# A change to a kernel

A Trainium2 kernel in Tile. Each change is traced through the code before it is run; then its result is given, and at the end why.

## The inputs

The reference program's inputs, by name, type and shape:

~~~text
x: float32 [16, 128, 512]
ctx_2048: float32 [16, 128, 512]
L0_xattn_Wq: float32 [128, 128]
L0_xattn_bq: float32 [128]
L0_xattn_Wk: float32 [128, 128]
L0_xattn_bk: float32 [128]
L0_xattn_Wv: float32 [128, 128]
L0_xattn_bv: float32 [128]
L0_xattn_Wo: float32 [128, 128]
L0_xattn_bo: float32 [128]
L0_ffn_gate_w: float32 [32, 512]
L0_ffn_w_gate_proj: float32 [32, 192, 512]
L0_ffn_w_up_proj: float32 [32, 192, 512]
L0_ffn_w_down_proj: float32 [32, 512, 192]
~~~

## The kernel

This version passes the check below.

~~~python
from contextlib import ExitStack
import numpy as np
import concourse.bass as bass
import concourse.tile as tile
from concourse import mybir
from concourse.masks import make_identity
from concourse._compat import with_exitstack
F32 = mybir.dt.float32
AF = mybir.ActivationFunctionType
ALU = mybir.AluOpType
AX = mybir.AxisListType
PSUM = bass.MemoryType.PSUM
P = 128
B, C, T = 16, 128, 512
HEADS, HD = 8, 16
NG, HPG = 2, 4
SLOT = 32
NT = T // P
E, I, TOPK = 32, 192, 8
NPAIR = E // 2
NC3 = 2 * I // P
NK = T // P
GB = 4
NGRP = B // GB
EPS = 1e-5
VW = HPG * (P + HD)
LOWEST = -3.0e38
@with_exitstack
def kernel_body(
    ctx: ExitStack,
    tc: tile.TileContext,
    x: bass.AP,
    c: bass.AP,
    wqk: bass.AP,
    bqk: bass.AP,
    wvo: bass.AP,
    bv: bass.AP,
    bo: bass.AP,
    rope: bass.AP,
    gate: bass.AP,
    wg: bass.AP,
    wu: bass.AP,
    wd: bass.AP,
    out: bass.AP,
):
    nc = tc.nc
    const = ctx.enter_context(tc.tile_pool(name="const", bufs=1))
    wpool = ctx.enter_context(tc.tile_pool(name="weights", bufs=2))
    xs = [const.tile([P, T], F32, tag=f"x{b}", name=f"x{b}") for b in range(B)]
    xnT = [const.tile([P, NK, GB * P], F32, tag=f"xnT{g}", name=f"xnT{g}") for g in range(NGRP)]
    mw = [const.tile([P, E], F32, tag=f"mw{b}", name=f"mw{b}") for b in range(B)]
    ident = const.tile([P, P], F32, tag="ident", name="ident")
    make_identity(nc, ident)
    eps = const.tile([P, 1], F32, tag="eps", name="eps")
    nc.vector.memset(eps, EPS)
    for b in range(GB):
        nc.sync.dma_start(xs[b], x[b])
    wqk_sb = const.tile([P, 2, 2, NG, P], F32, tag="wqk", name="wqk_sb")
    nc.sync.dma_start(wqk_sb, wqk)
    bqk_sb = const.tile([P, 2, 2, NG], F32, tag="bqk", name="bqk_sb")
    nc.sync.dma_start(bqk_sb, bqk)
    rope_sb = const.tile([P, 2, T], F32, tag="rope", name="rope_sb")
    nc.sync.dma_start(rope_sb, rope)
    wvo_sb = const.tile([P, 2, C], F32, tag="wvo", name="wvo_sb")
    nc.sync.dma_start(wvo_sb, wvo)
    bv_sb = const.tile([P, NT, C], F32, tag="bv", name="bv_sb")
    nc.sync.dma_start(bv_sb, bv)
    bo_sb = const.tile([P, 1], F32, tag="bo", name="bo_sb")
    nc.sync.dma_start(bo_sb, bo)
    gate_sb = const.tile([P, NK, E], F32, tag="gate", name="gate_sb")
    def load_pair(p):
        wg_sb = wpool.tile([P, NK, 2 * I], F32, tag="wg", name=f"wg{p}")
        wu_sb = wpool.tile([P, NK, 2 * I], F32, tag="wu", name=f"wu{p}")
        wd_sb = wpool.tile([P, NC3, T], F32, tag="wd", name=f"wd{p}")
        nc.sync.dma_start(wg_sb, wg[p])
        nc.sync.dma_start(wu_sb, wu[p])
        nc.sync.dma_start(wd_sb, wd[p])
        return wg_sb, wu_sb, wd_sb
    with ExitStack() as actx:
        keep = actx.enter_context(tc.tile_pool(name="keep", bufs=1))
        io = actx.enter_context(tc.tile_pool(name="io", bufs=2))
        qk = actx.enter_context(tc.tile_pool(name="qk", bufs=2))
        pp = actx.enter_context(tc.tile_pool(name="pp", bufs=3))
        small = actx.enter_context(tc.tile_pool(name="small", bufs=4))
        ps_s = actx.enter_context(tc.tile_pool(name="ps_s", bufs=2, space=PSUM))
        ps_m = actx.enter_context(tc.tile_pool(name="ps_m", bufs=4, space=PSUM))
        vpads = []
        for i in range(2):
            vp = keep.tile([P, NT, NG, VW], F32, tag=f"vpad{i}", name=f"vpad{i}")
            nc.gpsimd.memset(vp, 0.0)
            for sc in range(NT):
                nc.gpsimd.memset(
                    vp[:, sc].rearrange("p g (j w) -> p g j w", w=P + HD)[:, :, :, 64 : 64 + HD], 1.0
                )
            vpads.append(vp)
        maxes = []
        for i in range(2):
            mc = keep.tile([P, NT, HPG, SLOT], F32, tag=f"maxes{i}", name=f"maxes{i}")
            nc.gpsimd.memset(mc, 0.0)
            maxes.append(mc)
        def norm_stats(grp, which):
            mv = small.tile([P, GB, 2], F32, tag=f"mv{which}", name=f"mv{which}_{grp}", bufs=2)
            for i in range(GB):
                st = small.tile([P, 6], F32, tag="bnst", name=f"st{which}_{grp}_{i}")
                nc.vector.bn_stats(st, xs[grp * GB + i])
                nc.vector.bn_aggr(mv[:, i, :], st)
            std = small.tile([P, GB], F32, tag="std", name=f"std{which}_{grp}", bufs=2)
            nc.scalar.activation(std, mv[:, :, 1], AF.Sqrt, bias=eps, scale=1.0)
            rstd = small.tile([P, GB], F32, tag=f"rstd{which}", name=f"rstd{which}_{grp}", bufs=2)
            nc.vector.reciprocal(rstd, std)
            return mv, rstd
        def normed(b, stats, which):
            mv, rstd = stats
            i = b % GB
            xn = io.tile([P, T], F32, tag="xn", name=f"xn{which}_{b}")
            nc.vector.tensor_scalar(
                xn, xs[b], mv[:, i, 0:1], rstd[:, i : i + 1], ALU.subtract, ALU.mult
            )
            return xn
        def values(b, cb):
            ps = ps_m.tile([P, T], F32, tag="m", name=f"psv_{b}")
            for sc in range(NT):
                nc.tensor.matmul(
                    ps[:, sc * C : (sc + 1) * C],
                    cb[:, sc * P : (sc + 1) * P],
                    wvo_sb[:, 0, :],
                    start=True,
                    stop=True,
                )
            v3 = ps.rearrange("p (s g j w) -> p s g j w", s=NT, g=NG, j=HPG)
            b3 = bv_sb.rearrange("p s (g j w) -> p s g j w", g=NG, j=HPG)
            for g in range(NG):
                nc.vector.tensor_tensor(
                    vpads[b % 2][:, :, g, :].rearrange("p s (j w) -> p s j w", w=P + HD)[:, :, :, 0:HD],
                    v3[:, :, g],
                    b3[:, :, g],
                    ALU.add,
                )
        def project(b, g, side, src):
            parts = []
            for var in range(2):
                ps = ps_m.tile([P, T], F32, tag="m", name=f"psp_{b}_{g}_{side}_{var}")
                nc.tensor.matmul(ps, wqk_sb[:, side, var, g, :], src, start=True, stop=True)
                t = qk.tile([P, T], F32, tag=f"part{var}", name=f"part_{b}_{g}_{side}_{var}")
                nc.vector.scalar_tensor_tensor(
                    t, ps, bqk_sb[:, side, var, g : g + 1], rope_sb[:, var, :], ALU.add, ALU.mult
                )
                parts.append(t)
            r = qk.tile([P, T], F32, tag=f"qk{side}", name=f"qk_{b}_{g}_{side}")
            nc.gpsimd.tensor_tensor(r, parts[0], parts[1], ALU.add)
            return r
        def unit_maxes(b, g, q, k):
            mc = maxes[g]
            for tt in range(NT):
                for jp in range(HPG // 2):
                    s = ps_s.tile([P, 2, T], F32, tag="s", name=f"s1_{b}_{g}_{tt}_{jp}")
                    for i in range(2):
                        rows = slice((2 * jp + i) * SLOT, (2 * jp + i + 1) * SLOT)
                        nc.tensor.matmul(
                            s[:, i, :], q[rows, tt * P : (tt + 1) * P], k[rows, :], start=True, stop=True
                        )
                    nc.vector.tensor_reduce(mc[:, tt, 2 * jp : 2 * jp + 2, HD], s, AX.X, ALU.max)
                    yield
            ps = ps_m.tile([P, T], F32, tag="m", name=f"psmx_{b}_{g}")
            for tt in range(NT):
                nc.tensor.transpose(
                    ps[:, tt * P : (tt + 1) * P], mc[:, tt].rearrange("p j w -> p (j w)"), ident
                )
            qa = qk.tile([P, T], F32, tag="qa", name=f"qa_{b}_{g}")
            nc.vector.tensor_tensor(qa, q, ps, ALU.subtract)
            return qa
        def unit_attend(b, g, qa, k, oT):
            av = ps_m.tile([P, T], F32, tag="m", name=f"av_{b}_{g}")
            pend = None
            def weigh(sc, jp, pr):
                for i in range(2):
                    j = 2 * jp + i
                    nc.tensor.matmul(
                        av,
                        vpads[b % 2][:, sc, g, j * P : (j + 1) * P],
                        pr[:, i, :],
                        start=(sc == 0 and jp == 1 and i == 0),
                        stop=(sc == NT - 1 and jp == 0 and i == 1),
                    )
            for sc in range(NT):
                for jp in reversed(range(HPG // 2)):
                    s = ps_s.tile([P, 2, T], F32, tag="s", name=f"s2_{b}_{g}_{sc}_{jp}")
                    for i in range(2):
                        rows = slice((2 * jp + i) * SLOT, (2 * jp + i + 1) * SLOT)
                        nc.tensor.matmul(
                            s[:, i, :], k[rows, sc * P : (sc + 1) * P], qa[rows, :], start=True, stop=True
                        )
                    pr = pp.tile([P, 2, T], F32, tag="p", name=f"p_{b}_{g}_{sc}_{jp}")
                    nc.scalar.activation(pr, s, AF.Exp, scale=HD**-0.5)
                    if pend is not None:
                        weigh(*pend)
                    pend = (sc, jp, pr)
                    yield
            weigh(*pend)
            r = io.tile([64, T], F32, tag="rden", name=f"rden_{b}_{g}")
            nc.vector.reciprocal(r, av[64:128, :])
            nc.vector.tensor_tensor(oT[g * 64 : (g + 1) * 64, :], av[0:64, :], r, ALU.mult)
        def project_out(b, oT):
            ps = ps_m.tile([P, T], F32, tag="m", name=f"pso_{b}")
            nc.tensor.matmul(ps, wvo_sb[:, 1, :], oT, start=True, stop=True)
            nc.vector.scalar_tensor_tensor(xs[b], ps, bo_sb[:, 0:1], xs[b], ALU.add, ALU.add)
        def route(b, stats):
            grp, i = divmod(b, GB)
            xn = normed(b, stats, 2)
            ps = ps_m.tile([P, T], F32, tag="m", name=f"pst_{b}")
            for kk in range(NK):
                nc.tensor.transpose(
                    ps[:, kk * P : (kk + 1) * P], xn[:, kk * P : (kk + 1) * P], ident
                )
            nc.scalar.copy(
                xnT[grp][:, :, i * P : (i + 1) * P], ps.rearrange("p (k t) -> p k t", k=NK)
            )
            pl = ps_m.tile([P, T], F32, tag="m", name=f"psl_{b}")
            for kk in range(NK):
                nc.tensor.matmul(
                    pl[:, 0:E],
                    xnT[grp][:, kk, i * P : (i + 1) * P],
                    gate_sb[:, kk, :],
                    start=(kk == 0),
                    stop=(kk == NK - 1),
                )
            lg = small.tile([P, E], F32, tag="lg", name=f"lg_{b}")
            nc.vector.tensor_copy(lg, pl[:, 0:E])
            top = small.tile([P, TOPK], F32, tag="top", name=f"top_{b}")
            nc.vector.max(top, lg)
            rest = small.tile([P, E], F32, tag="rest", name=f"rest_{b}")
            nc.vector.match_replace(rest, top, lg, LOWEST)
            chosen = small.tile([P, E], F32, tag="chosen", name=f"chosen_{b}")
            nc.vector.tensor_tensor(chosen, lg, rest, ALU.not_equal)
            ntop = small.tile([P, 1], F32, tag="ntop", name=f"ntop_{b}")
            nc.vector.tensor_scalar_mul(ntop, top[:, 0:1], -1.0)
            ex = small.tile([P, E], F32, tag="ex", name=f"ex_{b}")
            nc.scalar.activation(ex, lg, AF.Exp, bias=ntop, scale=1.0)
            num = small.tile([P, E], F32, tag="num", name=f"num_{b}")
            nc.vector.tensor_tensor(num, ex, chosen, ALU.mult)
            den = small.tile([P, 1], F32, tag="den", name=f"den_{b}")
            nc.vector.tensor_reduce(den, num, AX.X, ALU.add)
            rden = small.tile([P, 1], F32, tag="rd", name=f"rd_{b}")
            nc.vector.reciprocal(rden, den)
            nc.vector.tensor_scalar_mul(mw[b], num, rden)
        stats1 = norm_stats(0, 1)
        pend = None
        oTs = {}
        def finish(unit):
            b, g, qa, k = unit
            if g == 0:
                oTs[b] = io.tile([P, T], F32, tag="oT", name=f"oT_{b}")
            yield from unit_attend(b, g, qa, k, oTs[b])
            if g == NG - 1:
                project_out(b, oTs.pop(b))
                if b % GB == GB - 1:
                    grp = b // GB
                    stats2 = norm_stats(grp, 2)
                    for bb in range(grp * GB, (grp + 1) * GB):
                        route(bb, stats2)
        for b in range(B):
            if b == 0:
                nc.sync.dma_start(gate_sb, gate)
            cb = io.tile([P, T], F32, tag="ctx", name=f"ctx_{b}", bufs=3)
            nc.sync.dma_start(cb, c[b])
            if b + GB < B:
                nc.sync.dma_start(xs[b + GB], x[b + GB])
            if b == GB - 1:
                pairs = [load_pair(0), load_pair(1)]
            if b % GB == 0 and b:
                stats1 = norm_stats(b // GB, 1)
            xn = normed(b, stats1, 1)
            values(b, cb)
            for g in range(NG):
                q = project(b, g, 0, xn)
                k = project(b, g, 1, cb)
                last = finish(pend) if pend is not None else iter(())
                ahead = unit_maxes(b, g, q, k)
                while True:
                    try:
                        next(ahead)
                    except StopIteration as done:
                        pend = (b, g, done.value, k)
                        break
                    next(last, None)
                for _ in last:
                    pass
        for _ in finish(pend):
            pass
    hp = ctx.enter_context(tc.tile_pool(name="h", bufs=3))
    sp = ctx.enter_context(tc.tile_pool(name="silu", bufs=3))
    ps_g = ctx.enter_context(tc.tile_pool(name="ps_g", bufs=2, space=PSUM))
    ps_o = ctx.enter_context(tc.tile_pool(name="ps_o", bufs=2, space=PSUM))
    def up(p, grp, w):
        wg_sb, wu_sb, _ = w
        h = hp.tile([P, NC3, GB * P], F32, tag="h", name=f"h_{p}_{grp}")
        for ch in range(NC3):
            cols = slice(ch * P, (ch + 1) * P)
            both = []
            for what, wt in (("g", wg_sb), ("u", wu_sb)):
                ps = ps_g.tile([P, GB * P], F32, tag=what, name=f"ps{what}_{p}_{grp}_{ch}")
                for kk in range(NK):
                    nc.tensor.matmul(
                        ps, wt[:, kk, cols], xnT[grp][:, kk, :], start=(kk == 0), stop=(kk == NK - 1)
                    )
                both.append(ps)
            sl = sp.tile([P, GB * P], F32, tag="sl", name=f"sl_{p}_{grp}_{ch}")
            nc.scalar.activation(sl, both[0], AF.Silu)
            nc.vector.tensor_tensor(h[:, ch, :], both[1], sl, ALU.mult)
        return h
    def down(p, grp, w, h):
        wd_sb = w[2]
        for i in range(GB):
            b = grp * GB + i
            toks = slice(i * P, (i + 1) * P)
            ya = ps_o.tile([P, T], F32, tag="ya", name=f"ya_{p}_{b}")
            yb = ps_o.tile([P, T], F32, tag="yb", name=f"yb_{p}_{b}")
            nc.tensor.matmul(ya, h[:, 0, toks], wd_sb[:, 0, :], start=True, stop=False)
            nc.tensor.matmul(ya, h[0:64, 1, toks], wd_sb[0:64, 1, :], start=False, stop=True)
            nc.tensor.matmul(yb, h[64:128, 1, toks], wd_sb[64:128, 1, :], start=True, stop=False)
            nc.tensor.matmul(yb, h[:, 2, toks], wd_sb[:, 2, :], start=False, stop=True)
            for y, e in ((ya, 2 * p), (yb, 2 * p + 1)):
                nc.vector.scalar_tensor_tensor(
                    xs[b], y, mw[b][:, e : e + 1], xs[b], ALU.mult, ALU.add
                )
            if p == NPAIR - 1:
                nc.sync.dma_start(out[b], xs[b])
    pend = None
    for p in range(NPAIR):
        w = pairs[p] if p < 2 else load_pair(p)
        for grp in range(NGRP):
            h = up(p, grp, w)
            if pend is not None:
                down(*pend)
            pend = (p, grp, w, h)
    down(*pend)
def _slots(w):
    w = np.asarray(w)
    heads = w.reshape((NG, HPG, HD) + w.shape[1:])
    swapped = np.concatenate([heads[:, :, HD // 2 :], heads[:, :, : HD // 2]], axis=2)
    r = np.zeros((2, NG, HPG, SLOT) + w.shape[1:], w.dtype)
    r[0, :, :, :HD] = heads
    r[1, :, :, :HD] = swapped
    return r.reshape((2, NG, P) + w.shape[1:])
def _rope():
    f32 = np.float32
    inv = f32(1.0) / np.power(f32(10000.0), np.arange(0, HD, 2, dtype=f32) / f32(HD))
    f = np.arange(T, dtype=f32)[None, :] * inv.astype(f32)[:, None]
    r = np.zeros((HPG, SLOT, 2, T), f32)
    half = HD // 2
    r[:, :half, 0] = r[:, half:HD, 0] = np.cos(f)
    r[:, :half, 1] = -np.sin(f)
    r[:, half:HD, 1] = np.sin(f)
    r[:, HD, 0] = 1.0
    return r.reshape(P, 2, T)
def kernel(**inputs):
    import concourse.bacc as _bacc
    from concourse.bass_utils import run_bass_kernel_spmd as _run
    a = {k: np.asarray(v) for k, v in inputs.items()}
    wqk = np.stack([_slots(a["L0_xattn_Wq"]), _slots(a["L0_xattn_Wk"])])
    bqk = np.stack([_slots(a["L0_xattn_bq"]), _slots(a["L0_xattn_bk"])])
    bqk.reshape(2, 2, NG, HPG, SLOT)[1, 0, :, :, HD] = 1.0
    gu = {
        n: a[f"L0_ffn_w_{n}_proj"].reshape(NPAIR, 2 * I, NK, P).transpose(0, 3, 2, 1)
        for n in ("gate", "up")
    }
    arrays = {
        "x": a["x"],
        "c": a["ctx_2048"],
        "wqk": wqk.transpose(4, 0, 1, 2, 3),
        "bqk": bqk.transpose(3, 0, 1, 2),
        "wvo": np.stack([a["L0_xattn_Wv"], a["L0_xattn_Wo"]]).transpose(2, 0, 1),
        "bv": np.broadcast_to(a["L0_xattn_bv"], (P, NT, C)),
        "bo": a["L0_xattn_bo"].reshape(C, 1),
        "rope": _rope(),
        "gate": a["L0_ffn_gate_w"].reshape(E, NK, P).transpose(2, 1, 0),
        "wg": gu["gate"],
        "wu": gu["up"],
        "wd": a["L0_ffn_w_down_proj"].transpose(0, 2, 1).reshape(NPAIR, NC3, P, T).transpose(0, 2, 1, 3),
    }
    nc = _bacc.Bacc("TRN2", target_bir_lowering=False, num_devices=1)
    sent, args = {}, []
    for name, v in arrays.items():
        sent[f"in_{name}_dram"] = v = np.ascontiguousarray(v)
        args.append(
            nc.dram_tensor(f"in_{name}_dram", v.shape, mybir.dt.from_np(v.dtype), kind="ExternalInput").ap()
        )
    args.append(nc.dram_tensor("out_dram", (B, C, T), F32, kind="ExternalOutput").ap())
    with tile.TileContext(nc) as tc:
        kernel_body(tc, *args)
    r = _run(nc, [sent], core_ids=[0])
    return r.results[0]["out_dram"]
~~~

## The check

Each version is built for the chip and then run in the instruction-level simulator with its race detector on. The run must end, and the outputs must be finite and agree with the reference within bounds. A version can fail by a data race, a semaphore race, a deadlock, NaN or inf, wrong values, a read of memory that it has not written, or a refusal by the build. The simulator fills memory that was never written with NaN and refuses most reads of bytes that still belong to an earlier tile. Tile gives a tile its slot at its first write; tiles of one tag take their slots in the order in which the code first writes them, while other ready work may be reordered; a deadlock over slots is found when the kernel is built. The race detector takes semaphore waits and drains, with what follows from them, as order. Queue order serves between TensorE's matmuls and transposes, except in the row-tile case below; on another engine it does not order a compute instruction's write after an earlier compute instruction's read, whatever the distance. It also counts as data races, when nothing orders them, two engines on one PSUM bank and 32-partition quadrant, reads included; two matmuls from different row tiles of one tiling mode into one bank and quadrant; and two Pool instructions in which different Q7 cores both read or both write the same 16 partitions, the cores being counted from each operand's start partition. A wait on an engine's compute instruction covers its earlier compute instructions. Most reads of SBUF or PSUM bytes last written under another tensor's name are refused, padding included.

## Change 1, to the kernel above

~~~diff
--- before.py
+++ after.py
@@ -6,6 +6,7 @@
 from concourse.masks import make_identity
 from concourse._compat import with_exitstack
 F32 = mybir.dt.float32
+I32 = mybir.dt.int32
 AF = mybir.ActivationFunctionType
 ALU = mybir.AluOpType
 AX = mybir.AxisListType
@@ -17,11 +18,17 @@
 SLOT = 32
 NT = T // P
 E, I, TOPK = 32, 192, 8
-NPAIR = E // 2
-NC3 = 2 * I // P
+IR = I - P
 NK = T // P
 GB = 4
 NGRP = B // GB
+CAP = 576
+HALF = CAP // 2
+NB = CAP // 32
+NM = -(-CAP // P)
+NSLOT = E * CAP
+ZROWS = 9
+FAR = float(1 << 20)
 EPS = 1e-5
 VW = HPG * (P + HD)
 LOWEST = -3.0e38
@@ -38,17 +45,24 @@
     bo: bass.AP,
     rope: bass.AP,
     gate: bass.AP,
-    wg: bass.AP,
-    wu: bass.AP,
+    route_c: bass.AP,
+    wgu: bass.AP,
     wd: bass.AP,
     out: bass.AP,
 ):
     nc = tc.nc
     const = ctx.enter_context(tc.tile_pool(name="const", bufs=1))
-    wpool = ctx.enter_context(tc.tile_pool(name="weights", bufs=2))
+    wpool = ctx.enter_context(tc.tile_pool(name="weights", bufs=3))
+    dram = ctx.enter_context(tc.tile_pool(name="dram", bufs=1, space=bass.MemoryType.DRAM))
+    xall = dram.tile([B * P, T], F32, tag="xall", name="xall")
+    xslot = dram.tile([NSLOT, T], F32, tag="xslot", name="xslot")
+    yslot = dram.tile([NSLOT, T], F32, tag="yslot", name="yslot")
     xs = [const.tile([P, T], F32, tag=f"x{b}", name=f"x{b}") for b in range(B)]
-    xnT = [const.tile([P, NK, GB * P], F32, tag=f"xnT{g}", name=f"xnT{g}") for g in range(NGRP)]
-    mw = [const.tile([P, E], F32, tag=f"mw{b}", name=f"mw{b}") for b in range(B)]
+    slots = [const.tile([P, TOPK], I32, tag=f"slot{b}", name=f"slot{b}") for b in range(B)]
+    w8 = [const.tile([P, TOPK], F32, tag=f"w8_{b}", name=f"w8_{b}") for b in range(B)]
+    wover = const.tile([P, B, E], F32, tag="wover", name="wover")
+    taken = [const.tile([P, E], F32, tag=f"taken{i}", name=f"taken{i}") for i in range(2)]
+    nc.vector.memset(taken[0], 0.0)
     ident = const.tile([P, P], F32, tag="ident", name="ident")
     make_identity(nc, ident)
     eps = const.tile([P, 1], F32, tag="eps", name="eps")
@@ -68,14 +82,13 @@
     bo_sb = const.tile([P, 1], F32, tag="bo", name="bo_sb")
     nc.sync.dma_start(bo_sb, bo)
     gate_sb = const.tile([P, NK, E], F32, tag="gate", name="gate_sb")
-    def load_pair(p):
-        wg_sb = wpool.tile([P, NK, 2 * I], F32, tag="wg", name=f"wg{p}")
-        wu_sb = wpool.tile([P, NK, 2 * I], F32, tag="wu", name=f"wu{p}")
-        wd_sb = wpool.tile([P, NC3, T], F32, tag="wd", name=f"wd{p}")
-        nc.sync.dma_start(wg_sb, wg[p])
-        nc.sync.dma_start(wu_sb, wu[p])
-        nc.sync.dma_start(wd_sb, wd[p])
-        return wg_sb, wu_sb, wd_sb
+    route_sb = const.tile([P, 2 * P + E], F32, tag="route", name="route_sb")
+    def load_expert(e, name):
+        wgu_sb = wpool.tile([P, NK, 2 * I], F32, tag="wgu", name=f"wgu{name}")
+        wd_sb = wpool.tile([P, 2, T], F32, tag="wd", name=f"wd{name}")
+        nc.sync.dma_start(wgu_sb, wgu[e])
+        nc.sync.dma_start(wd_sb, wd[e])
+        return wgu_sb, wd_sb
     with ExitStack() as actx:
         keep = actx.enter_context(tc.tile_pool(name="keep", bufs=1))
         io = actx.enter_context(tc.tile_pool(name="io", bufs=2))
@@ -93,6 +106,12 @@
                     vp[:, sc].rearrange("p g (j w) -> p g j w", w=P + HD)[:, :, :, 64 : 64 + HD], 1.0
                 )
             vpads.append(vp)
+        zeros = keep.tile([P, ZROWS * T], F32, tag="zeros", name="zeros")
+        nc.gpsimd.memset(zeros, 0.0)
+        for r in range(0, NSLOT, P * ZROWS):
+            nc.scalar.dma_start(
+                xslot[r : r + P * ZROWS, :].rearrange("(p r) t -> p (r t)", r=ZROWS), zeros
+            )
         maxes = []
         for i in range(2):
             mc = keep.tile([P, NT, HPG, SLOT], F32, tag=f"maxes{i}", name=f"maxes{i}")
@@ -205,24 +224,19 @@
             nc.tensor.matmul(ps, wvo_sb[:, 1, :], oT, start=True, stop=True)
             nc.vector.scalar_tensor_tensor(xs[b], ps, bo_sb[:, 0:1], xs[b], ALU.add, ALU.add)
         def route(b, stats):
-            grp, i = divmod(b, GB)
             xn = normed(b, stats, 2)
+            nc.sync.dma_start(xall[b * P : (b + 1) * P, :], xn)
             ps = ps_m.tile([P, T], F32, tag="m", name=f"pst_{b}")
             for kk in range(NK):
                 nc.tensor.transpose(
                     ps[:, kk * P : (kk + 1) * P], xn[:, kk * P : (kk + 1) * P], ident
                 )
-            nc.scalar.copy(
-                xnT[grp][:, :, i * P : (i + 1) * P], ps.rearrange("p (k t) -> p k t", k=NK)
-            )
+            xt = io.tile([P, NK, P], F32, tag="xt", name=f"xt_{b}")
+            nc.scalar.copy(xt, ps.rearrange("p (k t) -> p k t", k=NK))
             pl = ps_m.tile([P, T], F32, tag="m", name=f"psl_{b}")
             for kk in range(NK):
                 nc.tensor.matmul(
-                    pl[:, 0:E],
-                    xnT[grp][:, kk, i * P : (i + 1) * P],
-                    gate_sb[:, kk, :],
-                    start=(kk == 0),
-                    stop=(kk == NK - 1),
+                    pl[:, 0:E], xt[:, kk, :], gate_sb[:, kk, :], start=(kk == 0), stop=(kk == NK - 1)
                 )
             lg = small.tile([P, E], F32, tag="lg", name=f"lg_{b}")
             nc.vector.tensor_copy(lg, pl[:, 0:E])
@@ -232,6 +246,31 @@
             nc.vector.match_replace(rest, top, lg, LOWEST)
             chosen = small.tile([P, E], F32, tag="chosen", name=f"chosen_{b}")
             nc.vector.tensor_tensor(chosen, lg, rest, ALU.not_equal)
+            pr = ps_m.tile([P, T], F32, tag="m", name=f"psr_{b}")
+            nc.tensor.matmul(pr[:, 0:E], route_sb[:, 0:P], chosen, start=True, stop=False)
+            nc.tensor.matmul(pr[:, 0:E], route_sb[:, P : 2 * P], taken[b % 2], start=False, stop=True)
+            nc.vector.tensor_tensor(taken[(b + 1) % 2], taken[b % 2], chosen, ALU.add)
+            fits = small.tile([P, E], F32, tag="fits", name=f"fits_{b}")
+            nc.vector.scalar_tensor_tensor(fits, pr[:, 0:E], float(CAP), chosen, ALU.is_lt, ALU.mult)
+            key = small.tile([P, E], F32, tag="key", name=f"key_{b}")
+            nc.vector.tensor_tensor(key, pr[:, 0:E], route_sb[:, 2 * P : 2 * P + E], ALU.add)
+            nc.vector.tensor_tensor(key, key, fits, ALU.mult)
+            key8 = small.tile([P, TOPK], F32, tag="key8", name=f"key8_{b}")
+            nc.vector.max(key8, key)
+            far = small.tile([P, TOPK], F32, tag="far", name=f"far_{b}")
+            nc.vector.tensor_scalar(far, key8, 0.0, FAR, ALU.is_equal, ALU.mult)
+            nc.vector.scalar_tensor_tensor(slots[b], key8, -1.0, far, ALU.add, ALU.add)
+            for k in range(TOPK):
+                put = nc.gpsimd.indirect_dma_start(
+                    out=xslot,
+                    out_offset=bass.IndirectOffsetOnAxis(ap=slots[b][:, k : k + 1], axis=0),
+                    in_=xn,
+                    in_offset=None,
+                    bounds_check=NSLOT - 1,
+                    oob_is_err=False,
+                )
+                tc.declare_no_dep(put.ins, group="puts", reason="no slot is given twice")
+                tc.add_to_no_dep_group("puts", put.ins)
             ntop = small.tile([P, 1], F32, tag="ntop", name=f"ntop_{b}")
             nc.vector.tensor_scalar_mul(ntop, top[:, 0:1], -1.0)
             ex = small.tile([P, E], F32, tag="ex", name=f"ex_{b}")
@@ -242,7 +281,20 @@
             nc.vector.tensor_reduce(den, num, AX.X, ALU.add)
             rden = small.tile([P, 1], F32, tag="rd", name=f"rd_{b}")
             nc.vector.reciprocal(rden, den)
-            nc.vector.tensor_scalar_mul(mw[b], num, rden)
+            w = small.tile([P, E], F32, tag="w", name=f"w_{b}")
+            nc.vector.tensor_scalar_mul(w, num, rden)
+            wf = small.tile([P, E], F32, tag="wf", name=f"wf_{b}")
+            nc.vector.tensor_tensor(wf, w, fits, ALU.mult)
+            nc.vector.tensor_tensor(wover[:, b, :], w, wf, ALU.subtract)
+            same = small.tile([P, TOPK, E], F32, tag="same", name=f"same_{b}", bufs=2)
+            nc.vector.tensor_tensor(
+                same,
+                key.unsqueeze(1).to_broadcast([P, TOPK, E]),
+                key8.unsqueeze(2).to_broadcast([P, TOPK, E]),
+                ALU.is_equal,
+            )
+            nc.vector.tensor_tensor(same, same, wf.unsqueeze(1).to_broadcast([P, TOPK, E]), ALU.mult)
+            nc.vector.tensor_reduce(w8[b], same, AX.X, ALU.add)
         stats1 = norm_stats(0, 1)
         pend = None
         oTs = {}
@@ -261,12 +313,13 @@
         for b in range(B):
             if b == 0:
                 nc.sync.dma_start(gate_sb, gate)
+                nc.sync.dma_start(route_sb, route_c)
             cb = io.tile([P, T], F32, tag="ctx", name=f"ctx_{b}", bufs=3)
             nc.sync.dma_start(cb, c[b])
             if b + GB < B:
                 nc.sync.dma_start(xs[b + GB], x[b + GB])
             if b == GB - 1:
-                pairs = [load_pair(0), load_pair(1)]
+                ready = [load_expert(e, e) for e in range(3)]
             if b % GB == 0 and b:
                 stats1 = norm_stats(b // GB, 1)
             xn = normed(b, stats1, 1)
@@ -287,53 +340,135 @@
                     pass
         for _ in finish(pend):
             pass
-    hp = ctx.enter_context(tc.tile_pool(name="h", bufs=3))
+    xp = ctx.enter_context(tc.tile_pool(name="xp", bufs=2))
+    hp = ctx.enter_context(tc.tile_pool(name="h", bufs=2))
     sp = ctx.enter_context(tc.tile_pool(name="silu", bufs=3))
-    ps_g = ctx.enter_context(tc.tile_pool(name="ps_g", bufs=2, space=PSUM))
+    gp = ctx.enter_context(tc.tile_pool(name="gather", bufs=8))
+    ps_u = ctx.enter_context(tc.tile_pool(name="ps_u", bufs=2, space=PSUM))
     ps_o = ctx.enter_context(tc.tile_pool(name="ps_o", bufs=2, space=PSUM))
-    def up(p, grp, w):
-        wg_sb, wu_sb, _ = w
-        h = hp.tile([P, NC3, GB * P], F32, tag="h", name=f"h_{p}_{grp}")
-        for ch in range(NC3):
-            cols = slice(ch * P, (ch + 1) * P)
-            both = []
-            for what, wt in (("g", wg_sb), ("u", wu_sb)):
-                ps = ps_g.tile([P, GB * P], F32, tag=what, name=f"ps{what}_{p}_{grp}_{ch}")
+    pf = ps_o.tile([P, T], F32, tag="y", name="ps_count")
+    nc.tensor.matmul(pf[:, 0:E], route_sb[:, P : 2 * P], taken[B % 2], start=True, stop=True)
+    most = const.tile([P, 1], F32, tag="most", name="most")
+    nc.vector.tensor_reduce(most, pf[:, 0:E], AX.X, ALU.max)
+    over = const.tile([P, 1], I32, tag="over", name="over")
+    nc.vector.tensor_scalar(over, most, float(CAP), None, ALU.is_gt)
+    def turned(rows, n, name):
+        xg = xp.tile([P, CAP // 32, P], F32, tag="xg", name=f"xg{name}")
+        xt = xp.tile([P, NK, CAP], F32, tag="xt", name=f"xt{name}")
+        for a in range(4):
+            nc.sync.dma_start(
+                xg[32 * a : 32 * (a + 1), 0 : n // 32, :],
+                rows[:, a * P : (a + 1) * P].rearrange("(b j) q -> j b q", j=32),
+            )
+        nc.vector.transpose(
+            xt[:, :, 0:n].rearrange("p c (b j) -> p b c j", j=32),
+            xg[:, 0 : n // 32, :].rearrange("p b (c i) -> p b c i", i=32),
+        )
+        return xt
+    def expert(w, xt, n, name, emit):
+        wgu_sb, wd_sb = w
+        half = n // 2
+        h1 = hp.tile([P, CAP], F32, tag="h1", name=f"h1_{name}")
+        h2 = hp.tile([P, CAP], F32, tag="h2", name=f"h2_{name}")
+        for hf in range(2):
+            cols = slice(hf * half, (hf + 1) * half)
+            ps = []
+            for ch in range(3):
+                p = ps_u.tile([P, T], F32, tag=f"u{ch}", name=f"psu_{name}_{hf}_{ch}")
                 for kk in range(NK):
                     nc.tensor.matmul(
-                        ps, wt[:, kk, cols], xnT[grp][:, kk, :], start=(kk == 0), stop=(kk == NK - 1)
+                        p[:, 0:half],
+                        wgu_sb[:, kk, ch * P : (ch + 1) * P],
+                        xt[:, kk, cols],
+                        start=(kk == 0),
+                        stop=(kk == NK - 1),
                     )
-                both.append(ps)
-            sl = sp.tile([P, GB * P], F32, tag="sl", name=f"sl_{p}_{grp}_{ch}")
-            nc.scalar.activation(sl, both[0], AF.Silu)
-            nc.vector.tensor_tensor(h[:, ch, :], both[1], sl, ALU.mult)
-        return h
-    def down(p, grp, w, h):
-        wd_sb = w[2]
-        for i in range(GB):
-            b = grp * GB + i
-            toks = slice(i * P, (i + 1) * P)
-            ya = ps_o.tile([P, T], F32, tag="ya", name=f"ya_{p}_{b}")
-            yb = ps_o.tile([P, T], F32, tag="yb", name=f"yb_{p}_{b}")
-            nc.tensor.matmul(ya, h[:, 0, toks], wd_sb[:, 0, :], start=True, stop=False)
-            nc.tensor.matmul(ya, h[0:64, 1, toks], wd_sb[0:64, 1, :], start=False, stop=True)
-            nc.tensor.matmul(yb, h[64:128, 1, toks], wd_sb[64:128, 1, :], start=True, stop=False)
-            nc.tensor.matmul(yb, h[:, 2, toks], wd_sb[:, 2, :], start=False, stop=True)
-            for y, e in ((ya, 2 * p), (yb, 2 * p + 1)):
+                ps.append(p)
+            s1 = sp.tile([P, HALF], F32, tag="s1", name=f"s1_{name}_{hf}")
+            nc.scalar.activation(s1[:, 0:half], ps[0][:, 0:half], AF.Silu)
+            nc.vector.tensor_tensor(h1[:, cols], ps[1][:, 0:half], s1[:, 0:half], ALU.mult)
+            s2 = sp.tile([P, HALF], F32, tag="s2", name=f"s2_{name}_{hf}")
+            nc.scalar.activation(s2[IR:P, 0:half], ps[2][0:IR, 0:half], AF.Silu)
+            lo = hf * half
+            while lo < (hf + 1) * half:
+                hi = min((lo // P + 1) * P, (hf + 1) * half)
+                to = IR * (lo // P % 2)
+                at = slice(lo - hf * half, hi - hf * half)
+                nc.vector.tensor_tensor(
+                    h2[to : to + IR, lo:hi], ps[2][IR:P, at], s2[IR:P, at], ALU.mult
+                )
+                lo = hi
+        for m0 in range(0, -(-n // P), 2):
+            ys = []
+            for m in range(m0, min(m0 + 2, -(-n // P))):
+                k = min(P, n - m * P)
+                y = ps_o.tile([P, T], F32, tag="y", name=f"psy_{name}_{m}")
+                nc.tensor.matmul(
+                    y[0:k, :], h1[:, m * P : m * P + k], wd_sb[:, 0, :], start=True, stop=False
+                )
+                ys.append((m, k, y))
+            for m, k, y in ys:
+                to = IR * (m % 2)
+                nc.tensor.matmul(
+                    y[0:k, :],
+                    h2[to : to + IR, m * P : m * P + k],
+                    wd_sb[to : to + IR, 1, :],
+                    start=False,
+                    stop=True,
+                )
+            for m, k, y in ys:
+                emit(m, k, y)
+    for e in range(E):
+        w = ready[e] if e < 3 else load_expert(e, e)
+        xt = turned(xslot[e * CAP : (e + 1) * CAP, :], CAP, f"_{e}")
+        yb = hp.tile([P, NM, T], F32, tag="yb", name=f"yb_{e}")
+        def keep_rows(m, k, y):
+            if m % 2:
+                nc.vector.tensor_copy(yb[0:k, m, :], y[0:k, :])
+            else:
+                nc.scalar.copy(yb[0:k, m, :], y[0:k, :])
+        expert(w, xt, CAP, f"{e}", keep_rows)
+        full = CAP // P
+        to = yslot[e * CAP : e * CAP + full * P, :].rearrange("(m p) t -> p m t", p=P)
+        nc.sync.dma_start(to, yb[:, 0:full, :])
+        if CAP % P:
+            nc.sync.dma_start(
+                yslot[e * CAP + full * P : (e + 1) * CAP, :], yb[0 : CAP % P, full, :]
+            )
+        if e >= E - TOPK:
+            k = E - 1 - e
+            for b in range(B):
+                g = gp.tile([P, T], F32, tag="g", name=f"g_{k}_{b}")
+                if k == TOPK - 1 and b < 8:
+                    nc.gpsimd.memset(g, 0.0)
+                nc.gpsimd.indirect_dma_start(
+                    out=g,
+                    out_offset=None,
+                    in_=yslot[0 : (e + 1) * CAP, :],
+                    in_offset=bass.IndirectOffsetOnAxis(ap=slots[b][:, k : k + 1], axis=0),
+                    bounds_check=(e + 1) * CAP - 1,
+                    oob_is_err=False,
+                )
                 nc.vector.scalar_tensor_tensor(
-                    xs[b], y, mw[b][:, e : e + 1], xs[b], ALU.mult, ALU.add
-                )
-            if p == NPAIR - 1:
-                nc.sync.dma_start(out[b], xs[b])
-    pend = None
-    for p in range(NPAIR):
-        w = pairs[p] if p < 2 else load_pair(p)
-        for grp in range(NGRP):
-            h = up(p, grp, w)
-            if pend is not None:
-                down(*pend)
-            pend = (p, grp, w, h)
-    down(*pend)
+                    xs[b], g, w8[b][:, k : k + 1], xs[b], ALU.mult, ALU.add
+                )
+                if k == 0:
+                    nc.sync.dma_start(out[b], xs[b])
+    flag = nc.values_load(over[0:1, 0:1], min_val=0, max_val=1)
+    with tc.If(flag > 0):
+        with tc.For_i(0, E, 1) as e:
+            w = load_expert(e, "_over")
+            for grp in range(NGRP):
+                n = GB * P
+                xt = turned(xall[grp * n : (grp + 1) * n, :], n, f"_over{grp}")
+                def add_rows(m, k, y):
+                    b = grp * GB + m
+                    nc.vector.scalar_tensor_tensor(
+                        xs[b], y, wover[:, b, bass.ds(e, 1)], xs[b], ALU.mult, ALU.add
+                    )
+                expert(w, xt, n, f"over{grp}", add_rows)
+        for b in range(B):
+            nc.sync.dma_start(out[b], xs[b])
 def _slots(w):
     w = np.asarray(w)
     heads = w.reshape((NG, HPG, HD) + w.shape[1:])
@@ -360,10 +495,20 @@
     wqk = np.stack([_slots(a["L0_xattn_Wq"]), _slots(a["L0_xattn_Wk"])])
     bqk = np.stack([_slots(a["L0_xattn_bq"]), _slots(a["L0_xattn_bk"])])
     bqk.reshape(2, 2, NG, HPG, SLOT)[1, 0, :, :, HD] = 1.0
-    gu = {
-        n: a[f"L0_ffn_w_{n}_proj"].reshape(NPAIR, 2 * I, NK, P).transpose(0, 3, 2, 1)
+    gate, up = (
+        a[f"L0_ffn_w_{n}_proj"].transpose(0, 2, 1).reshape(E, 4, NK, 32, I).transpose(0, 1, 3, 2, 4)
         for n in ("gate", "up")
-    }
+    )
+    wgu = np.concatenate([gate[..., :P], up[..., :P], gate[..., P:], up[..., P:]], axis=-1)
+    wd = a["L0_ffn_w_down_proj"].transpose(0, 2, 1)
+    route = np.concatenate(
+        [
+            np.triu(np.ones((P, P), np.float32), 1),
+            np.ones((P, P), np.float32),
+            np.broadcast_to(np.arange(E, dtype=np.float32) * CAP + 1, (P, E)),
+        ],
+        axis=1,
+    )
     arrays = {
         "x": a["x"],
         "c": a["ctx_2048"],
@@ -374,9 +519,9 @@
         "bo": a["L0_xattn_bo"].reshape(C, 1),
         "rope": _rope(),
         "gate": a["L0_ffn_gate_w"].reshape(E, NK, P).transpose(2, 1, 0),
-        "wg": gu["gate"],
-        "wu": gu["up"],
-        "wd": a["L0_ffn_w_down_proj"].transpose(0, 2, 1).reshape(NPAIR, NC3, P, T).transpose(0, 2, 1, 3),
+        "route": route,
+        "wgu": wgu.reshape(E, P, NK, 2 * I),
+        "wd": np.stack([wd[:, :P], np.concatenate([wd[:, P:], wd[:, P:]], axis=1)], axis=2),
     }
     nc = _bacc.Bacc("TRN2", target_bir_lowering=False, num_devices=1)
     sent, args = {}, []
~~~

### Trace

1. The diff in order.
 - Constants: `CAP = 576`, `HALF = 288`, `NB`, `NM = 5`, `NSLOT = 18432`, `ZROWS = 9`, `FAR = 2^20`. `wg`/`wu` become `wgu`, and `route_c` is new.
 - DRAM tiles `xall`, `xslot`, `yslot`. `xnT` and `mw` go; `slots` (int32), `w8`, `wover` and `taken[2]` come. `load_expert` uses 3 buffers.
 - `zeros` in `keep`; 16 scalar-queue DMAs clear `xslot`.
 - `route` stores `xn`, ranks tokens, scatters `xn` eight times and builds `w8` and `wover`.
 - Second phase: `turned` (vector transpose), `expert`, gathers with `g`, PSUM tags `u0..u2` and `y`.
 - An `If` on `over` with a `For_i` over experts.
 - Host: `wgu`, `wd` and `route` layouts.

2. Space in the attention phase, bytes per partition. const: `xs` 32768, wqk 4096, rope 4096, bv 2048, wover 2048, wvo 1024, route 1152 and small ones, about 49700. Weights: 3*(6144+4096) = 30720. keep: 36864+18432+4096 = 59392. io: 22528 with `xt`. qk 20480, pp 12288, small about 8000. The sum is about 203100 against about 212992, so it fits with some 9.6 KiB left. The second phase replaces the inner pools with 36864+29696+6912+16384, which is less. PSUM: 3 tags*2 + 2 = 8 banks. It fits.

3. Ranking. `route_sb[:, 0:P]` is `triu(...,1)`, so row m of `pr` counts the chosen among partitions k < m; the ones block adds the sum of `taken[b % 2]` over partitions. b=0 reads `taken[0]`, memset to 0, and writes `taken[1]`. b=15 reads `taken[1]` and writes `taken[0]`, and the later count uses `taken[B % 2] = taken[0]`. Both matmuls form one group in one bank, full height. The numbers are small integers, exact in fp32.

4. Keys. `key = (pos + e*576 + 1) * fits`; the largest is 31*576+576 = 18432, slot 18431 = `NSLOT - 1`. A dropped choice has key 0: slot = -1 + 1048576, beyond `bounds_check`, so it is skipped. `same` matches zeros too, but `wf` is 0 there. `key8` descends, so column k belongs to an expert no higher than 31-k. The gather of k = E-1-e after expert e therefore only touches `yslot[0:(e+1)*CAP]`; at e=24, k=7, the eighth largest is at most 24. This holds.

5. Does every `xslot` row exist before `turned` reads it? Chunks of 128*9 = 1152 rows, r = 0, 1152, ..., 17280: 16 chunks cover 18432. The puts overwrite rows after the zeros, and Tile sees both as writes of the one DRAM tile. Unused slots stay 0 and give silu(0)*0 = 0.

6. The puts: `tc.declare_no_dep(put.ins, group="puts", ...)`. Could two of them collide? Positions are unique per expert and token, so no row is named twice, in one DMA or across DMAs. Does the reader `xslot[e * CAP : ...]` wait for all 128 puts, not only the last? The Trainium skill's DMA page says that DMAs are not ordered by queue and that only the full semaphore shows the data landed. The declaration names only the group's members; the reading DMAs are outside it, and nothing printed removes their dependence. How the builder keeps several unordered writers is not printed. It remains a risk, not a finding.

7. `turned`. `xg[32a+j, b, q] = rows[32b+j, 128a+q]`. The 32x32 blocks give `xt[32a+i, c, 32b+j] = rows[32b+j, 128a+32c+i]`. The host reshapes 512 features as (4, NK, 32) and transposes to (a, i, c), so partition 32a+i and chunk c carry feature 128a+32c+i. They agree. Both sides are fp32 in SBUF with full quadrants, within the 32x32 block transpose of VectorE. For n=512, 16 blocks are written and read.

8. `expert`. Columns of `wgu`: gate 0:128, up 0:128, then gate and up 64 each; `ps[2][0:64]` is gate and `[64:128]` is up. `s2[64:128]` comes from ScalarE, and the VectorE product reads `ps[2][64:128]` only after `s2`, so the two engines do not meet on one bank there. Splits: hf 0 gives 0-128, 128-256, 256-288; hf 1 gives 288-384, 384-512, 512-576. Rows `to` alternate 0, 64, 0, 64, 0, as `IR * (m % 2)` reads them. `wd` carries the tail rows twice, so rows 64:128 hold the same weights.

9. Row tiles. m even uses rows 0:64, m odd rows 64:128; a pair uses two banks. Can one bank see row 64 and row 0 with no order? With five `y` tiles per expert the slots flip: expert 1's m=0 lands where expert 0's m=3 (rows 64:128) was. That tile must first be copied out by `keep_rows`, and the copy waits for its matmul, so the write is ordered. Within a tile the 128-row matmul opens and the 64-row one closes, a different tiling mode. m=4 has k=64 and writes and reads `y[0:64]` only.

10. `yb` and `yslot`. `yb[:, 0:4]` and `yb[0:64, 4]` are written before the two DMAs, and 512+64 rows cover the expert. Every gathered row lies in a finished expert.

11. Gather with skipped rows. `if k == TOPK - 1 and b < 8` clears only the first eight `g` tiles. If a token has an out-of-range slot, rows of a later `g` are skipped by its gather, and `scalar_tensor_tensor` reads them. When does it occur? Only if some expert receives more than 576 tokens. 2048*8/32 = 512 is the mean; an independent spread is about sqrt(2048*0.25*0.75) = 20, somewhat more with unequal gate rows. 576 lies near three deviations. The counts are data and not printed; no overflow is the likelier case.

12. The `If`. `over` is 0 without overflow, so the body is built but not run. It must still build: `wgu[e]`, `wd[e]` and `wover[:, b, bass.ds(e, 1)]` take the loop value, and tiles of old tags fit their slots (n=512 is at most 576). `xall` is fully written by 16 stores. `xs[b]` is stored at k=0 and again inside under tracked order.

13. Slots. `xn` has two buffers and is now held until eight puts land; those wait on the zeros, which wait on a memset, with no path back to a later `xn`. `ready` takes three buffers and e=3 waits for expert 0. No cycle is seen.

14. Weighing: layouts, indices and bank use all agree. The riskiest new access is the reading of `xslot` after unordered puts; uniqueness of `key` closes the puts themselves, and `turned`'s DMAs stand outside the group. Next is step 11, met only on overflow. A pass is the likelier forecast.

Verdict before the run: it passes the check (chance of passing: 66 in 100).

### Result

The version passed the check. It also gave the right result on a Trainium2 chip.

## Why change 1 passed

A near version produced NaN or inf:

~~~text
NonfiniteError: xslot_64 has 7808 nan elements, 10.590277777777777%
~~~

From that version to this one:

~~~diff
--- before.py
+++ after.py
@@ -28,4 +28,5 @@
 NM = -(-CAP // P)
 NSLOT = E * CAP
+ZROWS = 9
 FAR = float(1 << 20)
 EPS = 1e-5
@@ -106,4 +107,10 @@
                 )
             vpads.append(vp)
+        zeros = keep.tile([P, ZROWS * T], F32, tag="zeros", name="zeros")
+        nc.gpsimd.memset(zeros, 0.0)
+        for r in range(0, NSLOT, P * ZROWS):
+            nc.scalar.dma_start(
+                xslot[r : r + P * ZROWS, :].rearrange("(p r) t -> p (r t)", r=ZROWS), zeros
+            )
         maxes = []
         for i in range(2):
@@ -424,13 +431,9 @@
         full = CAP // P
         to = yslot[e * CAP : e * CAP + full * P, :].rearrange("(m p) t -> p m t", p=P)
-        puts = [nc.sync.dma_start(to, yb[:, 0:full, :])]
+        nc.sync.dma_start(to, yb[:, 0:full, :])
         if CAP % P:
-            puts.append(
-                nc.sync.dma_start(
-                    yslot[e * CAP + full * P : (e + 1) * CAP, :], yb[0 : CAP % P, full, :]
-                )
+            nc.sync.dma_start(
+                yslot[e * CAP + full * P : (e + 1) * CAP, :], yb[0 : CAP % P, full, :]
             )
-        for put in puts:
-            tc.declare_no_dep(put.ins, group="gets", reason="no token's later slots lie here")
         if e >= E - TOPK:
             k = E - 1 - e
@@ -439,13 +442,12 @@
                 if k == TOPK - 1 and b < 8:
                     nc.gpsimd.memset(g, 0.0)
-                get = nc.gpsimd.indirect_dma_start(
+                nc.gpsimd.indirect_dma_start(
                     out=g,
                     out_offset=None,
-                    in_=yslot,
+                    in_=yslot[0 : (e + 1) * CAP, :],
                     in_offset=bass.IndirectOffsetOnAxis(ap=slots[b][:, k : k + 1], axis=0),
-                    bounds_check=NSLOT - 1,
+                    bounds_check=(e + 1) * CAP - 1,
                     oob_is_err=False,
                 )
-                tc.add_to_no_dep_group("gets", get.ins)
                 nc.vector.scalar_tensor_tensor(
                     xs[b], g, w8[b][:, k : k + 1], xs[b], ALU.mult, ALU.add
~~~

The exposed place is `xslot`. The indirect puts fill only the slots that tokens were given, while `turned` reads all 576 rows of an expert. The line that keeps this right is the loop `for r in range(0, NSLOT, P * ZROWS)`, which stores `zeros` over 16 chunks of 1152 rows, 18432 in all, before the puts overwrite the used rows. An empty slot then holds 0.

The near version lacks `zeros` and that loop. Its message counts 7808 nan elements at 10.590277777777777%, so the access covered 73728 elements: 576 rows times the 128 columns of `rows[:, a * P : (a + 1) * P]`. 7808 / 128 is 61 whole rows, so 515 slots of that expert were filled. The message names only the buffer, so the reading DMA in `turned` is the likely instruction.

The deciding rule comes from the check: memory never written holds NaN. The message shows it at work. The puts share a group only with each other, and `key` gives each choice its own row. The reads of `xslot` stand outside that group, and the race detector found nothing there.

The trace in hindsight. Step 5 decided it: it counted 16 chunks covering 18432 rows and asked who writes a row before `turned` reads it. Step 6 left open how the builder orders a reader after several unordered puts; the pass settles that for this program in the simulator, and the correct chip result agrees. Step 11 rested on unprinted counts, a guess. The lines it blamed, `if k == TOPK - 1 and b < 8`, are in the passing version, and what they do when an expert receives more than 576 tokens is not run as far as anything printed shows. The near message fits 515 tokens for one expert. Step 12's `If` body was built; whether it executed is likewise not shown.

To carry over. When a change scatters rows into a padded buffer that is later read whole, count the rows the scatter can leave unwritten and find the write that covers them before the read.
